# Moving the output-projection evacuation and residual add off VectorE for most batches, and folding the expert region offset into the rank matmul

A Trainium2 kernel in raw Bass, reviewed for correctness before it was run.

## The reference

~~~python
import numpy as np
import jax
import jax.numpy as jnp
def _softmax(x, axis=-1):
    return jax.nn.softmax(x, axis=axis)
def _gelu(x):
    return jax.nn.gelu(x, approximate=True)
def _silu(x):
    return jax.nn.silu(x)
def _sigmoid(x):
    return jax.nn.sigmoid(x)
def _layernorm(x, axis=-1, eps=1e-05):
    m = jnp.mean(x, axis=axis, keepdims=True)
    v = jnp.var(x, axis=axis, keepdims=True)
    return (x - m) / jnp.sqrt(v + eps)
def _scatter_add(tgt, idx, src, axis=0):
    return tgt.at[idx].add(src)
def _segment_sum(src, seg, n):
    return jax.ops.segment_sum(src, seg, n)
kernel_name = 'mk_seq_postln_d1_jaxref_r8_557d6e'
def setup_inputs(seed: int=0):
    np.random.seed(seed)
    _w = jnp.asarray
    def _L0_attn_setup():
        import math
        import jax, jax.numpy as jnp
        import numpy as np
        E = 128
        H = 16
        KVH = 8
        N_REP = H // KVH
        HD = E // H // 2
        DEPTH = 12
        LAMBDA_INIT = 0.8 - 0.6 * math.exp(-0.3 * DEPTH)
        EPS = 1e-06
        ROPE_BASE = 10000.0
        def rope_tables(T):
            inv_freq = 1.0 / ROPE_BASE ** (np.arange(0, HD, 2, dtype=np.float32) / HD)
            t = np.arange(T, dtype=np.float32)
            freqs = np.outer(t, inv_freq)
            return (jnp.asarray(np.cos(freqs)), jnp.asarray(np.sin(freqs)))
        def apply_rope(x, cos, sin):
            d = x.shape[-1] // 2
            c = cos[None, :, None, :]
            s = sin[None, :, None, :]
            x1, x2 = (x[..., :d], x[..., d:])
            return jnp.concatenate([x1 * c + x2 * s, -x1 * s + x2 * c], axis=-1)
        def causal_attn(q, k, v, scale):
            T = q.shape[1]
            mask = jnp.tril(jnp.ones((T, T), dtype=bool))
            s = jnp.einsum('bthd,bshd->bhts', q, k) * scale
            s = jnp.where(mask[None, None], s, jnp.finfo(s.dtype).min)
            p = jax.nn.softmax(s, axis=-1)
            return jnp.einsum('bhts,bshd->bthd', p, v)
        key = jax.random.key(seed)
        ks = jax.random.split(key, 10)
        s = 0.02
        return {'x': jax.random.normal(ks[0], (4, 128, E), jnp.float32), 'Wq': jax.random.normal(ks[1], (E, E), jnp.float32) * s, 'Wk': jax.random.normal(ks[2], (E, E // N_REP), jnp.float32) * s, 'Wv': jax.random.normal(ks[3], (E, E // N_REP), jnp.float32) * s, 'Wo': jax.random.normal(ks[4], (E, E), jnp.float32) * s, 'lambda_q1': jax.random.normal(ks[5], (HD,), jnp.float32) * 0.1, 'lambda_k1': jax.random.normal(ks[6], (HD,), jnp.float32) * 0.1, 'lambda_q2': jax.random.normal(ks[7], (HD,), jnp.float32) * 0.1, 'lambda_k2': jax.random.normal(ks[8], (HD,), jnp.float32) * 0.1, 'rms_w': jnp.ones((2 * HD,), jnp.float32)}
    _L0_attn_in = _L0_attn_setup()
    def _L0_ffn_setup():
        import jax, jax.numpy as jnp
        import numpy as np
        B, S, DIM, FFN, E = (4, 256, 128, 512, 8)
        key = jax.random.key(seed)
        k0, k1, k2, k3 = jax.random.split(key, 4)
        scale = 0.02
        return {'hidden_states': jax.random.normal(k0, (B, S, DIM), jnp.float32), 'router_w': jax.random.normal(k1, (DIM, E), jnp.float32) * scale, 'router_b': jnp.zeros((E,), jnp.float32), 'w1': jax.random.normal(k2, (E, DIM, 2 * FFN), jnp.float32) * scale, 'w2': jax.random.normal(k3, (E, FFN, DIM), jnp.float32) * scale}
    _L0_ffn_in = _L0_ffn_setup()
    _d = {'L0_attn_x': _L0_attn_in['x'], 'L0_attn_Wq': _L0_attn_in['Wq'], 'L0_attn_Wk': _L0_attn_in['Wk'], 'L0_attn_Wv': _L0_attn_in['Wv'], 'L0_attn_Wo': _L0_attn_in['Wo'], 'L0_attn_lambda_q1': _L0_attn_in['lambda_q1'], 'L0_attn_lambda_k1': _L0_attn_in['lambda_k1'], 'L0_attn_lambda_q2': _L0_attn_in['lambda_q2'], 'L0_attn_lambda_k2': _L0_attn_in['lambda_k2'], 'L0_attn_rms_w': _L0_attn_in['rms_w'], 'L0_ffn_router_w': _L0_ffn_in['router_w'], 'L0_ffn_router_b': _L0_ffn_in['router_b'], 'L0_ffn_w1': _L0_ffn_in['w1'], 'L0_ffn_w2': _L0_ffn_in['w2']}
    _x0 = _d['L0_attn_x']
    _d['L0_attn_x'] = jax.random.normal(jax.random.fold_in(jax.random.key(seed), 1), (8, 512, 128), dtype=_x0.dtype)
    del _x0
    return _d
def reference(L0_attn_x, L0_attn_Wq, L0_attn_Wk, L0_attn_Wv, L0_attn_Wo, L0_attn_lambda_q1, L0_attn_lambda_k1, L0_attn_lambda_q2, L0_attn_lambda_k2, L0_attn_rms_w, L0_ffn_router_w, L0_ffn_router_b, L0_ffn_w1, L0_ffn_w2):
    def _L0_attn_ref(x, Wq, Wk, Wv, Wo, lambda_q1, lambda_k1, lambda_q2, lambda_k2, rms_w):
        import math
        import jax, jax.numpy as jnp
        import numpy as np
        E = 128
        H = 16
        KVH = 8
        N_REP = H // KVH
        HD = E // H // 2
        DEPTH = 12
        LAMBDA_INIT = 0.8 - 0.6 * math.exp(-0.3 * DEPTH)
        EPS = 1e-06
        ROPE_BASE = 10000.0
        def rope_tables(T):
            inv_freq = 1.0 / ROPE_BASE ** (np.arange(0, HD, 2, dtype=np.float32) / HD)
            t = np.arange(T, dtype=np.float32)
            freqs = np.outer(t, inv_freq)
            return (jnp.asarray(np.cos(freqs)), jnp.asarray(np.sin(freqs)))
        def apply_rope(x, cos, sin):
            d = x.shape[-1] // 2
            c = cos[None, :, None, :]
            s = sin[None, :, None, :]
            x1, x2 = (x[..., :d], x[..., d:])
            return jnp.concatenate([x1 * c + x2 * s, -x1 * s + x2 * c], axis=-1)
        def causal_attn(q, k, v, scale):
            T = q.shape[1]
            mask = jnp.tril(jnp.ones((T, T), dtype=bool))
            s = jnp.einsum('bthd,bshd->bhts', q, k) * scale
            s = jnp.where(mask[None, None], s, jnp.finfo(s.dtype).min)
            p = jax.nn.softmax(s, axis=-1)
            return jnp.einsum('bhts,bshd->bthd', p, v)
        B, T, _ = x.shape
        q = (x @ Wq).reshape(B, T, 2 * H, HD)
        k = (x @ Wk).reshape(B, T, 2 * KVH, HD)
        v = (x @ Wv).reshape(B, T, KVH, 2, HD)
        cos, sin = rope_tables(T)
        q = apply_rope(q, cos, sin)
        k = apply_rope(k, cos, sin)
        q = q.reshape(B, T, H, 2, HD)
        k = k.reshape(B, T, KVH, 2, HD)
        q1, q2 = (q[:, :, :, 0], q[:, :, :, 1])
        k1, k2 = (k[:, :, :, 0], k[:, :, :, 1])
        vcat = v.reshape(B, T, KVH, 2 * HD)
        k1 = jnp.repeat(k1, N_REP, axis=2)
        k2 = jnp.repeat(k2, N_REP, axis=2)
        vcat = jnp.repeat(vcat, N_REP, axis=2)
        scale = HD ** (-0.5)
        attn1 = causal_attn(q1, k1, vcat, scale)
        attn2 = causal_attn(q2, k2, vcat, scale)
        lambda_1 = jnp.exp(jnp.sum(lambda_q1 * lambda_k1))
        lambda_2 = jnp.exp(jnp.sum(lambda_q2 * lambda_k2))
        lambda_full = lambda_1 - lambda_2 + LAMBDA_INIT
        attn = attn1 - lambda_full * attn2
        rms = jnp.sqrt(jnp.mean(attn * attn, axis=-1, keepdims=True) + EPS)
        attn = attn / rms * rms_w
        attn = attn * (1.0 - LAMBDA_INIT)
        attn = attn.reshape(B, T, H * 2 * HD)
        return attn @ Wo
    def _L0_ffn_ref(hidden_states, router_w, router_b, w1, w2):
        import jax, jax.numpy as jnp
        import numpy as np
        B, S, DIM, FFN, E = (4, 256, 128, 512, 8)
        b, s, d = hidden_states.shape
        x = hidden_states.reshape(-1, d)
        logits = x @ router_w + router_b
        route = jax.nn.softmax(logits, axis=1)
        max_prob = jnp.max(route, axis=1, keepdims=True)
        max_ind = jnp.argmax(route, axis=1)
        out = jnp.zeros_like(x)
        num_experts = w1.shape[0]
        for e in range(num_experts):
            h = x @ w1[e]
            a, g = jnp.split(h, 2, axis=1)
            y = jax.nn.silu(a) * g @ w2[e]
            out = jnp.where((max_ind == e)[:, None], y, out)
        out = out * max_prob
        return out.reshape(b, s, d)
    x = L0_attn_x
    x = _layernorm(x + _L0_attn_ref(x, L0_attn_Wq, L0_attn_Wk, L0_attn_Wv, L0_attn_Wo, L0_attn_lambda_q1, L0_attn_lambda_k1, L0_attn_lambda_q2, L0_attn_lambda_k2, L0_attn_rms_w), axis=-1)
    x = _layernorm(x + _L0_ffn_ref(x, L0_ffn_router_w, L0_ffn_router_b, L0_ffn_w1, L0_ffn_w2), axis=-1)
    return x
_drawn_inputs = setup_inputs
def setup_inputs(seed=0):
    import zlib
    import numpy as np
    out = dict(_drawn_inputs(seed))
    spreads = {'L0_attn_rms_w': (1.0, 0.6), 'L0_ffn_router_b': (0.0, 0.8)}
    factors = {'L0_attn_Wq': 3.682,
     'L0_attn_Wk': 3.663,
     'L0_attn_lambda_q1': 8.0,
     'L0_attn_lambda_k1': 8.0,
     'L0_attn_lambda_q2': 8.0,
     'L0_attn_lambda_k2': 8.0,
     'L0_ffn_router_w': 8.0,
     'L0_ffn_w1': 8.0,
     'L0_ffn_w2': 8.0}
    for name, (base, spread) in spreads.items():
        noise = np.random.default_rng([zlib.crc32(name.encode()), seed]).standard_normal(out[name].shape)
        drawn = base * np.exp(spread * noise) if base else spread * noise
        out[name] = jnp.asarray(drawn.astype(out[name].dtype))
    for name, factor in factors.items():
        out[name] = (out[name] * factor).astype(out[name].dtype)
    return out
~~~

## The kernel before

This version passed the check below.

Parts that the change does not touch are left out, as marked.

~~~python
import math
from contextlib import ExitStack
import numpy as np
import concourse.bass as bass
from concourse import mybir
F32 = mybir.dt.float32
BF16 = mybir.dt.bfloat16
U32 = mybir.dt.uint32
I32 = mybir.dt.int32
ALU = mybir.AluOpType
ACT = mybir.ActivationFunctionType
AX = mybir.AxisListType
B, T, E = 8, 512, 128
P = 128
H, KVH = 16, 8
HD = E // H // 2
NI = T // P
NX = 8
FFN = 512
NF = FFN // P
LAMBDA_INIT = 0.8 - 0.6 * math.exp(-0.3 * 12)
RMS_EPS, LN_EPS = 1e-6, 1e-5
MASKED = -1e30
BIG = 3e38
MINUS_ONES = float(np.uint32(0xBF80BF80).view(np.float32))
Q_PART = [0, 0, 0, 1, 1, 2]
K_PART = [0, 1, 2, 0, 1, 0]
TERMS = len(Q_PART)
L = 64
NB = T // L
KROWS = TERMS * HD
MAXROWS = 3
VW = 2 * HD + 1
SUPER = KVH // 2
NS = B * SUPER
CH = [0, 8, 1, 7, 2, 6, 3, 5, 4]
NC = len(CH)
NU = 2 * NC
LAG = 2
PHASES = NS + LAG
STEPS = [(0, 1), (2, 3), (3, 2), (4, 5), (5, 4), (6, 7), (7, 6), (8, 8)]
PIECES = [(0, 0, 256), (0, 256, T), (2, 448, T), (1, 64, 288), (1, 288, T), (4, 384, T), (3, 128, T), (5, 192, T),
          (6, 320, T), (7, 256, T)]
PV_AT = {3: [0], 5: [1, 2], 6: [3], 7: [4, 5], 8: [6]}
PV_TAIL_AT = {0: [7], 1: [8, 9]}
NPV = len(PIECES)
NEWTON = 15
FLOOR = 2 * HD * RMS_EPS
SLOT = 256
NSLOT = B * T // SLOT + NX - 1
NTILE = B * T // P
PAD = T + SLOT
REGION = B * T + PAD
GROUP_BATCH = [B - 3, B - 2, B - 1]
FULL = [-((NX * (SLOT - 1) - T * (b + 1)) // SLOT) for b in GROUP_BATCH[:2]]
COUNT = [FULL[0], FULL[1] - FULL[0], NSLOT - FULL[1]]
FIRST = [0, FULL[0], FULL[1]]
BLOCKS = B * T // P + NX - 1 - 2 * FULL[1]
SHORT = 2 * COUNT[2] - BLOCKS
PAIRS = COUNT[2] - SHORT
ORDER = list(range(COUNT[2]))
COLUMN = list(range(FIRST[2])) + [FIRST[2] + i for i in ORDER]
WIDE = [2] * FIRST[2] + [2 if i < PAIRS else 1 for i in ORDER]
def before(j, steps):
    return sum(steps(i) for i in range(j))
def ln_before(j):
# ... lines 67 to 71 left out
def outs_before(j, par):
    return before(j, lambda i: 16 * WIDE[i] if i % 2 == par else 0)
SORTED_ROWS = NX * REGION + PAD
RING = 4
WRING = 10
LAST = NSLOT - 2
XW = E + 2
PAIR_USES = [(2, "turn_max", 1), (4, "turn_ot", 3)]
BATCH_USES = [(6, "q", -4), (8, "q2", -4), (2, "k", -3), (6, "k2", -3), (2, "v", -2)]
FOR_DVE = ("wo", "router", "rank")
CHAIN = {"turn_attn": (8, 8), "wo": (9, 8), "norm": (10, 3), "turn_x1": (10, 8), "router": (11, 2),
         "chances": (11, 6), "rank": (12, 2), "sort": (12, 6)}
CHAIN_SHORT = {"turn_attn": (8, 2), "wo": (8, 4), "norm": (8, 5), "turn_x1": (9, 1), "router": (9, 3),
               "chances": (9, 4), "rank": (9, 6), "sort": (9, 7)}
CHAIN_USES = ["turn_attn", "wo", "turn_x1", "router", "rank"]
TAIL = [("turn_ot", NS - 1)] + [(name, B - 1) for name in CHAIN_USES]
TAIL_NO = {use: n for n, use in enumerate(TAIL)}
JOBS = {"guess": (7, 8, 3), "stats": (9, 17, 6), "choose": (11, 6, 8), "chance": (12, 0, 2),
        "place": (12, 8, 3)}
JOBS_SHORT = {"stats": (8, 9), "choose": (9, 7), "chance": (9, 12), "place": (9, 13)}
def jobs_at(g, u):
    for b in range(B - 1):
        for name, (lag, first, steps) in JOBS.items():
            if b == B - 2 and name in JOBS_SHORT:
                lag, first = JOBS_SHORT[name]
                if (SUPER * b + lag, first) == (g, u):
                    for k in range(steps):
                        yield name, b, k
            else:
                k = (g - SUPER * b - lag) * NU + u - first
                if 0 <= k < steps:
                    yield name, b, k
def chain_at(name, g, t):
    for b in range(B - 1):
        lag, slot = (CHAIN_SHORT if b == B - 2 else CHAIN)[name]
# ... lines 107 to 109 left out
def uses(g, t):
# ... lines 111 to 114 left out
    for slot, name, lag in BATCH_USES:
        b = (g - lag) // SUPER
        if slot == t and (g - lag) % SUPER == 0 and 1 <= b < B:
            found.append((name, b))
    for name in CHAIN_USES:
        b = chain_at(name, g, t)
        if b is not None:
            found.append((name, b))
    return found
def rings():
    nat, st, nat_out, st_out = {}, {}, 0, 0
    nat_at, st_at = [], []
    for g in range(PHASES):
        for t in range(NC):
            if g < NS:
                for u in (2 * t, 2 * t + 1):
# ... lines 131 to 133 left out
            if 0 <= g - LAG < NS:
                for u in (2 * t, 2 * t + 1):
                    st["exp", g - LAG, u] = len(st_at)
                    st_out += 1
                    st_at.append(st_out)
            for name, n in uses(g, t):
                if name in FOR_DVE:
                    nat[name, n] = len(nat_at)
                    nat_out += 1
                    nat_at.append(nat_out)
                else:
                    st[name, n] = len(st_at)
                    st_out += 4 if name == "v" else 1
                    st_at.append(st_out)
    return nat, st, nat_at, st_at
NAT_NO, ST_NO, NAT_OUT, ST_OUT = rings()
NAT_RING, ST_RING = 3, 4
def build(nc, xT, x, wq, wv, wo, lam, rms, router_w, router_b, w12, c_rope, c_sign, c_ident, c_mask, c_tri, c_iota,
          c_rows, c_pad, out):
    with ExitStack() as ctx:
        def sb(name, shape, dt=F32):
            return ctx.enter_context(nc.sbuf_tensor(name, shape, dt))
        def bank(name, width=512):
            return ctx.enter_context(nc.psum_tensor(name, [P, width], F32))
        def sem(name):
            return ctx.enter_context(nc.semaphore(name))
        qk_parts = nc.dram_tensor("qk_parts", (B, 2, 2, SUPER * 2, TERMS, HD // 2, 4, T), BF16).ap()
        max_rows = nc.dram_tensor("max_rows", (NS, 2, 3, 2, 2, NB, L), BF16).ap()
        x_sorted = nc.dram_tensor("x_sorted", (SORTED_ROWS, XW), F32).ap()
        rope = sb("rope", [P, 4, T])
        spread_s = sb("spread_s", [P, T + 4 * P], BF16)
        ident = sb("ident", [P, P])
        bits = sb("bits", [P, 6, P], BF16)
        ident_b = bits[:, 0, :]
        unit_h = bits[:, 1, :].rearrange("p (h m) -> p h m", h=2)
        mask_h, turned_h = (bits[:, 2 + 2 * i:4 + 2 * i, :].rearrange("p h (n t) -> p h n t", n=2) for i in range(2))
        tri = sb("tri", [P, 2, P], BF16)
        iota = sb("iota", [P, 4 * 16 + 2 * NX + NX * NX + 5 * 16 + SLOT // P + 1 + NTILE])
        wq_s = sb("wq_s", [P, 4, P])
        sign = sb("sign", [P, P])
        wv_s = sb("wv_s", [P, KVH * 2 * HD])
        wo_s = sb("wo_s", [P, P])
        wo_n = sb("wo_n", [P, P])
# ... lines 177 to 225 left out
        BT = [P, NI, NX]
# ... lines 227 to 239 left out
        NG = max(COUNT)
# ... lines 241 to 260 left out
        NL = COUNT[2]
# ... lines 262 to 277 left out
        XS = RING * SLOT // P * XW
# ... lines 279 to 358 left out
        s_silu = sem("s_silu")
        s_u = sem("s_u")
        s_y = sem("s_y")
        s_ln = sem("s_ln")
        s_rs2 = sem("s_rs2")
        s_norm = sem("s_norm")
        s_last = sem("s_last")
        s_outs = [sem("s_outs0"), sem("s_outs1")]
        block = ctx.enter_context(nc.Block())
        RT_STEPS = 12
        def wait(eng, s, n):
            if not isinstance(n, int) or n > 0:
                eng.wait_ge(s, n)
        def nat_wait(eng, no):
            if no >= NAT_RING:
                eng.wait_ge(s_nfree, NAT_OUT[no - NAT_RING])
        def st_wait(eng, no):
            if no >= ST_RING:
                eng.wait_ge(s_sfree, ST_OUT[no - ST_RING])
        def place(name, n):
            if (name, n) in TAIL_NO:
                return pv_b, s_tail, TAIL_NO[name, n], s_tfree
            if name in FOR_DVE:
                return nat_b[NAT_NO[name, n] % NAT_RING], s_nat, NAT_NO[name, n], s_nfree
            return st_b[ST_NO[name, n] % ST_RING], s_st, ST_NO[name, n], s_sfree
        def emptied(eng, name, n):
            if (name, n) in TAIL_NO:
                eng.wait_ge(s_tfree, TAIL_NO[name, n] + 1)
            elif name in FOR_DVE:
                eng.wait_ge(s_nfree, NAT_OUT[NAT_NO[name, n]])
            else:
                eng.wait_ge(s_sfree, ST_OUT[ST_NO[name, n]])
        def batch_of(g, lag):
            b = (g - lag) // SUPER
            return b if (g - lag) % SUPER == 0 and 0 <= b < B else None
        def over(a, shape, axis):
            return a.unsqueeze(axis).to_broadcast(shape)
        io_floor, io_ceil, io_j, io_row = (iota[:, 16 * i:16 * i + 16] for i in range(4))
        io_code, io_region = (iota[:, 64 + NX * i:64 + NX * i + NX] for i in range(2))
        io_upto = iota[:, 80:80 + NX * NX].rearrange("p (e f) -> p e f", e=NX)
        io_two, io_index = (iota[:, 144 + 32 * i:176 + 32 * i].rearrange("p (a k) -> p a k", a=2) for i in range(2))
        io_off = iota[:, 208:224]
        io_lane, io_p = iota[:, 224:224 + SLOT // P], iota[:, 226:227]
        io_token = iota[:, 227:227 + NTILE]
        consts = [(ident[:, :], c_ident), (wo_s[:, :], wo),
                  (lam_s[:, :, :].rearrange("p a d -> p (a d)"), lam.partition_broadcast(P)), (rms_s[:, :], rms),
                  (rw_s[:, :], router_w), (rb_s[:, :], router_b.partition_broadcast(P)),
                  (tri[:, :, :], c_tri), (iota[:, :], c_iota),
                  (row_u[:, :, :].rearrange("p j a -> p (j a)"), c_rows)]
        ALL_CONST = 16 * len(consts)
        TERMS_OF = [sorted(enumerate(parts_of), key=lambda of: of[1]) for parts_of in (Q_PART, K_PART)]
        PART_DONE = [1, 3, 4]
        ROPE_ORDER, ROPE_BANK = [0, 2, 1, 3], [2, 3, 5, 6]
        HALF = [slice(0, T // 2), slice(T // 2, T)]
        def write_part(eng, bn, a, only, done=None):
            wait(eng, s_split[a], 4 * bn + PART_DONE[only])
            for term, part in TERMS_OF[a]:
                if part == only:
                    eng.dma_start(qk_parts[bn, a, :, :, term].rearrange("f x d w t -> (f x) (d w) t"),
                                  parts[:, a, part, :]).then_inc(done or s_written[a], 16)
        def write_parts(eng, bn, a):
            for part in range(len(PART_DONE)):
                write_part(eng, bn, a, part)
        def group_of(s, r):
            return L * (s % SUPER // 2) + L // 2 * r
        def load_rows(eng, dst, s, a, done):
            for r in range(2):
                lo = group_of(s, r)
# ... lines 427 to 429 left out
        STORED = 16 * TERMS
        EARLY = 16 * K_PART.count(0)
        def written(a, batches):
            return STORED * batches - (EARLY if a and batches else 0)
        LOADED = 16 * 2
        MAXED = 16 * 2
        @block.sync
        def _(sp):
# ... lines 438 to 465 left out
            for g in range(PHASES):
                if g == 2:
                    sp.dma_start(x_sorted[NX * REGION:SORTED_ROWS, :], c_pad).then_inc(s_spare, 16)
                if g + 1 < NS:
                    operands(g + 1)
# ... lines 471 to 476 left out
                b = batch_of(g, -2)
                if b and b + 1 < B:
                    wait(sp, s_sfree, ST_OUT[ST_NO["v", b]])
                    sp.dma_start(xt_s[:, :], xT[:, b + 1]).then_inc(s_xt, 16)
                for b in range(B - 1):
                    if g == SUPER * b + (CHAIN_SHORT if b == B - 2 else CHAIN)["wo"][0] + 1:
                        emptied(sp, "wo", b)
                        sp.dma_start(xn[:, :, :], x[(b + 1) * T:(b + 2) * T, :].rearrange("(i p) d -> p i d", p=P))\
                            .then_inc(s_xn, 16)
            def weights(j):
                if j in FIRST:
                    sp.wait_ge(s_es, FIRST.index(j) + 1)
                if j == RING:
# ... lines 490 to 494 left out
            AHEAD = {RING: list(range(RING, FIRST[2])), FIRST[2]: [FIRST[2]]}
# ... lines 496 to 528 left out
        def _(pe):
# ... lines 530 to 594 left out
            def pv(s, piece):
# ... lines 596 to 612 left out
                m.then_inc(s_pv, 1)
            def project(a, bk, cols, first=False):
                if first:
                    wait(pe, s_xr, 2)
# ... lines 617 to 622 left out
                for c in range(4):
                    lo, f = 32 * c, c // 2
                    m = pe.matmul(bk[lo:lo + 32, cols], wq_s[:, 2 * a + 1, lo:lo + 32], xr[:, 2 * f + 1, cols], start=False,
                                  stop=True)
                return m
            def project_v(bk):
                for i in range(NI):
                    m = pe.matmul(bk[:, L * i:L * i + L], xt_s[:, i * P:(i + 1) * P], wv_s[:, :], start=True, stop=True)
                return m
            def use(name, n):
                bk, done, no, _ = place(name, n)
                if (name, n) in TAIL_NO:
                    wait(pe, s_tfree, no)
                elif name in FOR_DVE:
                    nat_wait(pe, no)
                else:
                    st_wait(pe, no)
                if name == "turn_max":
                    wait(pe, s_msp, 4 * (n + 1))
                    m = pe.transpose(bk[0:96, 0:P // 2].bitcast(BF16),
                                     msplit[:, :, :, :].rearrange("p c k q -> p (c k q)"), ident_b[:, :])
                elif name == "turn_ot":
                    wait(pe, s_const, ALL_CONST)
                    wait(pe, s_ot, n + 1)
# ... lines 647 to 659 left out
                elif name == "turn_x1":
                    wait(pe, s_x1, 4 * n + 4)
                    for i in range(NI):
                        m = pe.transpose(bk[:, i * P:(i + 1) * P], x1_all[:, NI * n + i, 0:E], ident[:, :])
# ... lines 664 to 669 left out
                elif name == "rank":
                    wait(pe, s_rt, RT_STEPS * n + 8)
                    own = bk[:, 0:NI * NX].rearrange("p (i e) -> p i e", i=NI)
                    pe.matmul(own, tri[:, 0, :], chosen[:, n % 2, :, :], start=True, stop=True)
                    for i in range(NI - 1):
                        shape = [P, NI - 1 - i, NX]
                        m = pe.matmul(own[:, i + 1:NI, :], tri[:, 1, :], over(chosen[:, n % 2, i, :], shape, 1),
                                      start=False, stop=True, skip_group_check=True)
                    if n:
                        m = pe.matmul(own, tri[:, 1, :], over(cnt[:, n, :], [P, NI, NX], 1), start=False, stop=True,
                                      skip_group_check=True)
                    if n in GROUP_BATCH:
                        m = pe.matmul(bk[:, NI * NX:NI * NX + NX], tri[:, 1, :], cnt[:, n + 1, :], start=True, stop=True)
                elif name == "v":
                    m = project_v(bk)
                else:
# ... lines 686 to 689 left out
            for n, i in enumerate(ROPE_ORDER):
                pe.matmul(banks[ROPE_BANK[n]][:, :], spread_s[0:12, T + P * i:T + P * i + P], spread_s[0:12, 0:T],
                          start=True, stop=True).then_inc(s_spread, 1)
            pe.wait_ge(s_wq, 16)
            for a in range(2):
                project(a, banks[a], slice(0, T), True).then_inc(s_first, 1)
            pe.wait_ge(s_wv, 16)
            project_v(banks[4]).then_inc(s_first, 1)
# ... lines 698 to 784 left out
        def _(act):
# ... lines 786 to 789 left out
            def exp(s, u):
                pos, r = u // 2, 1 - u % 2
                no = ST_NO["exp", s, u]
                wait(act, s_st, no + 1)
                if s:
                    piece = max(n for n in range(NPV) if pos in STEPS[PIECES[n][0]])
                    wait(act, s_pv, NPV * (s - 1) + piece + 1)
                nc.scalar.activation(prob[:, pos, r, :], st_b[no % ST_RING][:, :], ACT.Exp,
                                     scale=HD ** -0.5).then_inc(s_sfree, 1)
            def take_v(src, bn, done):
                for j in range(2):
                    for h in range(2):
                        nc.scalar.activation(v_aug[L * j:L * j + L, bn % 2, :, h:NB:2, VW * j:VW * j + 2 * HD],
                                             src[L * h:L * h + L, 0:NI * L]
                                             .rearrange("p (i k v) -> p k i v", k=KVH, v=2 * HD),
                                             ACT.Copy).then_inc(done, 1)
            def take(name, n):
                if name in FOR_DVE:
                    return
                bk, done, no, free = place(name, n)
                wait(act, done, no + 1)
                if name == "v":
                    wait(act, s_pv, NPV * SUPER * (n - 1))
                    take_v(bk, n, s_sfree)
                    return
                if name == "turn_max":
                    wait(act, s_mw, 32 * n)
                    dst, src = mturn[:, :], bk[0:96, 0:P // 2].bitcast(BF16)
                elif name == "turn_ot":
                    q = n % SUPER
                    if q == 0 and n:
                        wait(act, s_post, 4 * (n // SUPER - 1) + 1)
                    dst = on_s[:, :, 2 * q:2 * q + 2, :, :].rearrange("p i k r c -> p i (k r) c")
                    src = bk[:, :].rearrange("p (i t c) -> p i t c", i=NI, t=4)[:, :, :, 0:2 * VW]
                elif name == "turn_attn":
                    if n:
                        emptied(act, "wo", n - 1)
                    dst, src = dt_s[:, :], bk[:, :]
                elif name[0] in "qk":
                    a, cols = "qk".index(name[0]), HALF[len(name) - 1]
                    wait(act, s_split[a], 4 * n)
                    dst, src = rot[:, a, cols], bk[:, cols]
                else:
                    if n:
                        emptied(act, "router", n - 1)
                    dst, src = x1t[:, :], bk[:, :]
                nc.scalar.activation(dst, src, ACT.Copy).then_inc(free, 1)
            def chances(b):
                wait(act, s_rt, RT_STEPS * b + 2)
                wait(act, s_rt, RT_STEPS * (b - 1) + 9)
                nc.scalar.activation(chance[:, :, :].rearrange("p i e -> p (i e)"),
                                     less[:, :, :].rearrange("p i e -> p (i e)"), ACT.Exp).then_inc(s_rexp, 1)
            def take_ot(s):
                wait(act, s_pv, NPV * (s + 1))
                nc.scalar.activation(ot[:, :], pv_b[:, :], ACT.Copy).then_inc(s_ot, 1)
            def part(a, k):
                if k == 0:
                    wait(act, s_first, a + 1)
                wait(act, s_split[a], 2 * k)
                nc.scalar.activation(parts[:, a, k, :], (banks[a][:, :], rest[:, a, :])[k], ACT.Copy)\
                    .then_inc(s_split[a], 1)
            for n, i in enumerate(ROPE_ORDER):
                wait(act, s_xr, n + 1)
                nc.scalar.activation(rope[:, i, :], banks[ROPE_BANK[n]][:, :], ACT.Copy).then_inc(s_rows, 1)
            for a in range(2):
                for k in range(2):
                    part(a, k)
            write_part(act, 0, 1, 1)
            act.wait_ge(s_first, 3)
            act.wait_ge(s_vzero, 3)
            take_v(banks[4], 0, s_vaug)
            wait(act, s_written[0], STORED)
            load_rows(act, qd, 0, 0, s_qd[0])
            act.wait_ge(s_qd[0], LOADED)
            for dst, src in consts:
                nc.scalar.dma_start(dst, src).then_inc(s_const, 16)
            nc.scalar.dma_start(xn[:, :, :], x[0:T, :].rearrange("(i p) d -> p i d", p=P)).then_inc(s_xn, 16)
            act.wait_ge(s_lam, 2)
            nc.scalar.activation(lam_d[:, 2:4], lam_d[:, 0:2], ACT.Exp).then_inc(s_lexp, 1)
            for g in range(PHASES):
# ... lines 870 to 880 left out
            def normalise(j):
                n = j % RING
                wait(act, s_rs2, roots_before(j + 1))
                wait(act, s_outs[n % 2], outs_before(j, j % 2))
                for a in range(WIDE[j]):
                    nc.scalar.activation(ynorm[:, n % 2, a, :], ymix[:, n % 2, a, :], ACT.Identity,
                                         bias=shift2[:, n % 2, a:a + 1],
                                         scale=rstd2[:, n % 2, a:a + 1]).then_inc(s_norm, 1)
            def silu(j):
                for f in range(NF):
                    if (j, f) == (3, NF - 1):
                        chances(B - 1)
                    wait(act, s_h, NF * j + f + 1)
                    wait(act, s_u, NF * (j - 1) + f + 1)
                    nc.scalar.activation(sa[:, f, 0:P * WIDE[j]], banks[f][:, 0:P * WIDE[j]], ACT.Silu).then_inc(s_silu, 1)
            take_ot(NS - 1)
# ... lines 897 to 911 left out
        def _(pool):
# ... lines 913 to 942 left out
            def split_max(s):
# ... lines 944 to 946 left out
                if s:
                    wait(pool, s_sfree, ST_OUT[ST_NO["turn_max", s - 1]])
                nc.gpsimd.tensor_copy(msplit[:, :, 0, :], src).then_inc(s_msp, 1)
                wait(pool, s_msp, n + 1)
                nc.gpsimd.tensor_tensor(mrest[:, :, :], src, msplit[:, :, 0, :], ALU.subtract).then_inc(s_msp, 1)
                wait(pool, s_msp, n + 2)
                nc.gpsimd.tensor_copy(msplit[:, :, 1, :], mrest[:, :, :]).then_inc(s_msp, 1)
# ... lines 954 to 956 left out
            NH = NI * KVH * 2
            values = on_s[:, :, :, :, :].rearrange("p i k r (j v) -> p (i k r) j v", v=VW)
            heads = at[:, :, :].rearrange("p (n j) v -> p n j v", j=2)
            def over_total(b):
# ... lines 961 to 969 left out
                nc.gpsimd.tensor_tensor(heads[:, :, 0, :], values[:, :, 0, 0:2 * HD],
                                        over(values[:, :, 1, 2 * HD], [P, NH, 2 * HD], 2), ALU.mult).then_inc(s_low, 1)
                wait(pool, s_low, 2 * b + 1)
                nc.gpsimd.tensor_tensor(heads[:, :, 1, :], values[:, :, 1, 0:2 * HD],
                                        over(low[:, :], [P, NH, 2 * HD], 2), ALU.mult).then_inc(s_post, 1)
            def difference(b):
                wait(pool, s_post, 4 * b + 1)
# ... lines 977 to 1009 left out
                wait(pool, s_post, 4 * b + 3)
                if b:
                    wait(pool, s_sfree, ST_OUT[ST_NO["turn_attn", b - 1]])
                nc.gpsimd.tensor_tensor(dn[:, :, :], dif[:, :, :],
                                        rinv[:, :].unsqueeze(2).to_broadcast([P, NH, 2 * HD]), ALU.mult)\
                    .then_inc(s_post, 1)
            def layer_norm(b):
                wait(pool, s_bn, 8 * b + 8)
                wait(pool, s_rstd, 2 * b)
                wait(pool, s_x1, 4 * b)
                nc.gpsimd.tensor_scalar(vare[:, :], bag[:, :, 1], LN_EPS, None, ALU.add).then_inc(s_rstd, 1)
                wait(pool, s_rstd, 2 * b + 1)
                nc.gpsimd.tensor_tensor(rstd[:, :], vare[:, :], half[:, 0:NI], ALU.pow).then_inc(s_rstd, 1)
                wait(pool, s_rstd, 2 * b + 2)
                for i in range(NI):
                    nc.gpsimd.tensor_scalar(x1_all[:, NI * b + i, 0:E], res[:, i, :], bag[:, i, 0:1], rstd[:, i:i + 1],
                                            ALU.subtract, ALU.mult).then_inc(s_x1, 1)
            def sort(b):
                wait(pool, s_x1, NI * (b + 1))
                pool.wait_ge(s_zero, 3)
                wait(pool, s_rt, RT_STEPS * b + 10)
                wait(pool, s_pos, b + 1)
                if b == B - 1:
# ... lines 1033 to 1041 left out
            for g in range(PHASES):
                for t in range(NC):
# ... lines 1044 to 1058 left out
                    b = batch_of(g, 7)
                    if b is not None and t == 1:
                        square(b)
                    if b is not None and t == 5:
                        inverse_root(b)
                    if b is not None and t == 6:
                        rms_norm(b)
                    b = chain_at("norm", g, t)
                    if b is not None:
                        layer_norm(b)
                    b = chain_at("sort", g, t)
                    if b is not None:
                        sort(b)
            def scatter(j):
# ... lines 1073 to 1110 left out
        def _(dve):
            V = nc.vector
            V.memset(cnt[:, 0, :], 0.0).then_inc(s_zero, 1)
            V.memset(last[:, NX:NX + 1], 0.0).then_inc(s_zero, 1)
            V.memset(row0[:, NX:NX + 1], float(NX * REGION)).then_inc(s_mzero, 1)
            V.memset(row02[:, :, NX:NX + 1], float(NX * REGION)).then_inc(s_mzero, 1)
            def first_rest(a, k):
                wait(dve, s_split[a], 2 * k + 1)
                src, dst = ((banks[a][:, :], rest[:, a, :]), (rest[:, a, :], parts[:, a, 2, :]))[k]
                V.tensor_tensor(dst, src, parts[:, a, k, :], ALU.subtract).then_inc(s_split[a], 1)
            dve.wait_ge(s_xt, 16)
            for a in range(2):
# ... lines 1123 to 1135 left out
            NH = NI * KVH * 2
# ... lines 1137 to 1170 left out
            def pair_max(s):
                wait(dve, s_nfree, NAT_OUT[NAT_NO["max", s, NU - 1]])
                wait(dve, s_msp, 4 * (s - 2) + 2)
                V.tensor_reduce(mt[:, s % 2, :, 0, ::-1], mr[:, s % 2, :, 0:NB, 0:NB], AX.X, ALU.max).then_inc(s_mt, 1)
                V.tensor_reduce(mt[:, s % 2, :, 1, :], mr[:, s % 2, :, 1:NC, NB:2 * NB], AX.X, ALU.max).then_inc(s_mt, 1)
            def take(name, n):
                if name not in FOR_DVE:
                    return
                bk, done, no, free = place(name, n)
                wait(dve, done, no + 1)
                if name == "wo":
                    wait(dve, s_xn, 16 * (n + 1))
                    wait(dve, s_x1, 4 * n)
                    V.tensor_tensor(res[:, :, :], bk[:, :].rearrange("p (i d) -> p i d", i=NI), xn[:, :, :],
                                    ALU.add).then_inc(free, 1)
                elif name == "router":
                    wait(dve, s_rt, RT_STEPS * n)
                    V.tensor_tensor(logit[:, :, :], bk[:, :].rearrange("p (i d) -> p i d", i=NI)[:, :, 0:NX],
                                    over(rb_s[:, :], BT, 1), ALU.add).then_inc(free, 1)
                else:
                    if n in GROUP_BATCH:
                        V.tensor_copy(total[:, n - GROUP_BATCH[0], :], bk[:, NI * NX:NI * NX + NX]).then_inc(s_total, 1)
                    V.tensor_tensor(coded[:, :, :], bk[:, 0:NI * NX].rearrange("p (i e) -> p i e", i=NI),
                                    over(io_region, BT, 1), ALU.add).then_inc(free, 1)
            def stats(b, k):
                if k < NI:
                    emptied(dve, "wo", b)
                    V.bn_stats(bst[:, k, :], res[:, k, :]).then_inc(s_bn, 1)
                else:
                    wait(dve, s_bn, 8 * b + 4)
                    if k == NI:
                        dve.nop(nofuse=True)
                    for i in (2 * (k - NI), 2 * (k - NI) + 1):
                        V.bn_aggr(bag[:, i, :], bst[:, i, :]).then_inc(s_bn, 1)
            def choose(b, k):
                n, new = RT_STEPS * b, chosen[:, b % 2, :, :]
                wait(dve, s_rt, n + k)
                if k == 0:
                    emptied(dve, "router", b)
                    V.tensor_reduce(rmax[:, :], logit[:, :, :], AX.X, ALU.max).then_inc(s_rt, 1)
                elif k == 1:
                    wait(dve, s_rexp, b)
                    V.tensor_tensor(less[:, :, :], logit[:, :, :], over(rmax[:, :], BT, 2), ALU.subtract)\
                        .then_inc(s_rt, 1)
                elif k == 2:
                    V.tensor_tensor(coded[:, :, :], logit[:, :, :], over(rmax[:, :], BT, 2), ALU.is_equal)\
                        .then_inc(s_rt, 1)
                elif k == 3:
                    V.tensor_tensor(place_f[:, :, :], coded[:, :, :], over(io_code, BT, 1), ALU.mult).then_inc(s_rt, 1)
                elif k == 4:
                    V.tensor_reduce(rtop[:, :], place_f[:, :, :], AX.X, ALU.max).then_inc(s_rt, 1)
                elif k == 5:
                    V.tensor_tensor(new, place_f[:, :, :], over(rtop[:, :], BT, 2), ALU.is_equal).then_inc(s_rt, 1)
                elif k == 6:
                    V.tensor_reduce(cnt4[:, :], new.rearrange("p i e -> p e i"), AX.X, ALU.add).then_inc(s_rt, 1)
                else:
                    dve.wait_ge(s_zero, 3)
                    V.tensor_tensor(cnt[:, b + 1, :], cnt[:, b, :], cnt4[:, :], ALU.add).then_inc(s_rt, 1)
            def chance_of(b, k):
                wait(dve, s_rt, RT_STEPS * b + 8 + k)
                if k == 0:
                    wait(dve, s_rexp, b + 1)
                    V.tensor_reduce(rsum[:, :], chance[:, :, :], AX.X, ALU.add).then_inc(s_rt, 1)
                else:
                    V.reciprocal(x1_all[:, NI * b:NI * b + NI, E], rsum[:, :]).then_inc(s_rt, 1)
            def place_of(b, k):
                wait(dve, s_rt, RT_STEPS * b + 10 + k)
                if k == 0:
                    emptied(dve, "rank", b)
                    V.tensor_tensor(place_f[:, :, :], coded[:, :, :], chosen[:, b % 2, :, :], ALU.mult)\
                        .then_inc(s_rt, 1)
                elif k == 1:
                    V.tensor_reduce(pos_f[:, :], place_f[:, :, :], AX.X, ALU.add).then_inc(s_rt, 1)
                else:
                    V.tensor_copy(pos_u[:, NI * b:NI * b + NI], pos_f[:, :]).then_inc(s_pos, 1)
                    if b in GROUP_BATCH[:2]:
                        group(GROUP_BATCH.index(b))
            def job(name, b, k):
                if name == "guess":
                    first_guess(b, k)
                elif name == "stats":
# ... lines 1252 to 1357 left out
            def last_difference():
# ... lines 1359 to 1362 left out
                V.scalar_tensor_tensor(heads[:, :, 1, :], values[:, :, 1, 0:2 * HD], lam_n[:, 0:1],
                                       over(values[:, :, 0, 2 * HD], per_head, 2), ALU.mult, ALU.mult).then_inc(s_post, 1)
                wait(dve, s_floor, 3 * b7)
                V.tensor_tensor(both[:, :], values[:, :, 0, 2 * HD], values[:, :, 1, 2 * HD], ALU.mult)\
# ... lines 1367 to 1408 left out
            def last_norm():
                wait(dve, s_rstd, 2 * B)
                for i in range(NI):
                    V.tensor_scalar(x1_all[:, NI * b7 + i, 0:E], res[:, i, :], bag[:, i, 0:1], rstd[:, i:i + 1],
                                    ALU.subtract, ALU.mult).then_inc(s_x1, 1)
            def take_x(j):
                wait(dve, s_xturn, j + 1)
# ... lines 1416 to 1441 left out
            def last_rows_out(j):
# ... lines 1443 to 1445 left out
                V.tensor_scalar(ynorm[:, par, 0, :], ymix[:, par, 0, :], bag2[:, par, 0, 0:1], rstd2[:, par, 0:1],
                                ALU.subtract, ALU.mult).then_inc(s_last, 1)
            def gate(j, blocks=range(NF), turn_next=True):
                for f in blocks:
                    if f == NF - 1 and turn_next and j + 1 < NSLOT:
# ... lines 1451 to 1500 left out
def kernel(L0_attn_x, L0_attn_Wq, L0_attn_Wk, L0_attn_Wv, L0_attn_Wo, L0_attn_lambda_q1, L0_attn_lambda_k1,
# ... lines 1502 to 1523 left out
    to_rows = np.repeat(np.tile(np.eye(4), (3, 1)), P, 1).astype(ml_dtypes.bfloat16)
# ... lines 1525 to 1543 left out
    arrays = {
# ... lines 1545 to 1548 left out
        "rms": np.tile(np.asarray(L0_attn_rms_w), H)[:, None],
        "router_w": np.asarray(L0_ffn_router_w), "router_b": np.asarray(L0_ffn_router_b),
        "w12": np.concatenate([np.asarray(L0_ffn_w1), w2.reshape(NX, NF, P, E).transpose(0, 2, 1, 3)
                               .reshape(NX, P, NF * E)], 2).reshape(NX * P, 3 * FFN),
        "c_rope": np.concatenate([np.concatenate([high, middle, low]), to_rows], 1),
        "c_sign": np.broadcast_to(sign, (P, P)).astype(f), "c_ident": np.eye(P, dtype=f),
        "c_mask": np.concatenate([np.eye(P)[:, None], unit, causal, turned], 1).astype(ml_dtypes.bfloat16),
        "c_tri": np.stack([before, np.ones((P, P), f)], 1).astype(ml_dtypes.bfloat16), "c_iota": iota,
        "c_rows": spare.astype(np.uint32),
        "c_pad": np.zeros((PAD, XW), f),
    }
    arrays = {"in_" + k: np.ascontiguousarray(v) for k, v in arrays.items()}
    nc = bacc.Bacc("TRN2", target_bir_lowering=False, num_devices=1)
    args = [nc.dram_tensor(k, v.shape, mybir.dt.from_np(v.dtype), kind="ExternalInput").ap()
            for k, v in arrays.items()]
    args.append(nc.dram_tensor("out_dram", (B * T + NSLOT * SLOT, E), F32, kind="ExternalOutput").ap())
# ... lines 1565 to 1568 left out
~~~

## The change

The change takes work off VectorE. For batches 0 to 5, ScalarE copies the `wo` product out of a score-ring bank into `res`, GpSimd adds `xn` in place, and VectorE's `stats` job runs slightly later behind a new semaphore `s_res`. The last two batches keep the direct VectorE path. In the routing part, TensorE adds the region offset `e * REGION` inside the `rank` accumulation, so VectorE multiplies by `chosen` straight from PSUM and the `place` job drops from three steps to two.

~~~diff
--- before.py
+++ after.py
@@ -77,18 +77,18 @@
 LAST = NSLOT - 2
 XW = E + 2
 PAIR_USES = [(2, "turn_max", 1), (4, "turn_ot", 3)]
 BATCH_USES = [(6, "q", -4), (8, "q2", -4), (2, "k", -3), (6, "k2", -3), (2, "v", -2)]
-FOR_DVE = ("wo", "router", "rank")
+FOR_DVE = ("router", "rank")
 CHAIN = {"turn_attn": (8, 8), "wo": (9, 8), "norm": (10, 3), "turn_x1": (10, 8), "router": (11, 2),
          "chances": (11, 6), "rank": (12, 2), "sort": (12, 6)}
 CHAIN_SHORT = {"turn_attn": (8, 2), "wo": (8, 4), "norm": (8, 5), "turn_x1": (9, 1), "router": (9, 3),
                "chances": (9, 4), "rank": (9, 6), "sort": (9, 7)}
 CHAIN_USES = ["turn_attn", "wo", "turn_x1", "router", "rank"]
 TAIL = [("turn_ot", NS - 1)] + [(name, B - 1) for name in CHAIN_USES]
 TAIL_NO = {use: n for n, use in enumerate(TAIL)}
-JOBS = {"guess": (7, 8, 3), "stats": (9, 17, 6), "choose": (11, 6, 8), "chance": (12, 0, 2),
-        "place": (12, 8, 3)}
+JOBS = {"guess": (7, 8, 3), "stats": (10, 3, 6), "choose": (11, 6, 8), "chance": (12, 0, 2),
+        "place": (12, 8, 2)}
 JOBS_SHORT = {"stats": (8, 9), "choose": (9, 7), "chance": (9, 12), "place": (9, 13)}
 def jobs_at(g, u):
     for b in range(B - 1):
         for name, (lag, first, steps) in JOBS.items():
@@ -120,8 +120,10 @@
         b = chain_at(name, g, t)
         if b is not None:
             found.append((name, b))
     return found
+def for_dve(name, n):
+    return name in FOR_DVE or name == "wo" and n >= B - 2
 def rings():
     nat, st, nat_out, st_out = {}, {}, 0, 0
     nat_at, st_at = [], []
     for g in range(PHASES):
@@ -136,9 +138,9 @@
                     st["exp", g - LAG, u] = len(st_at)
                     st_out += 1
                     st_at.append(st_out)
             for name, n in uses(g, t):
-                if name in FOR_DVE:
+                if for_dve(name, n):
                     nat[name, n] = len(nat_at)
                     nat_out += 1
                     nat_at.append(nat_out)
                 else:
@@ -166,9 +168,11 @@
         bits = sb("bits", [P, 6, P], BF16)
         ident_b = bits[:, 0, :]
         unit_h = bits[:, 1, :].rearrange("p (h m) -> p h m", h=2)
         mask_h, turned_h = (bits[:, 2 + 2 * i:4 + 2 * i, :].rearrange("p h (n t) -> p h n t", n=2) for i in range(2))
-        tri = sb("tri", [P, 2, P], BF16)
+        tri_s = sb("tri_s", [P, 2 * P + NX], BF16)
+        tri = tri_s[:, 0:2 * P].rearrange("p (a m) -> p a m", a=2)
+        regions = tri_s[:, 2 * P:]
         iota = sb("iota", [P, 4 * 16 + 2 * NX + NX * NX + 5 * 16 + SLOT // P + 1 + NTILE])
         wq_s = sb("wq_s", [P, 4, P])
         sign = sb("sign", [P, P])
         wv_s = sb("wv_s", [P, KVH * 2 * HD])
@@ -361,12 +365,13 @@
         s_y = sem("s_y")
         s_ln = sem("s_ln")
         s_rs2 = sem("s_rs2")
         s_norm = sem("s_norm")
+        s_res = sem("s_res")
         s_last = sem("s_last")
         s_outs = [sem("s_outs0"), sem("s_outs1")]
         block = ctx.enter_context(nc.Block())
-        RT_STEPS = 12
+        RT_STEPS = 11
         def wait(eng, s, n):
             if not isinstance(n, int) or n > 0:
                 eng.wait_ge(s, n)
         def nat_wait(eng, no):
@@ -377,18 +382,23 @@
                 eng.wait_ge(s_sfree, ST_OUT[no - ST_RING])
         def place(name, n):
             if (name, n) in TAIL_NO:
                 return pv_b, s_tail, TAIL_NO[name, n], s_tfree
-            if name in FOR_DVE:
+            if for_dve(name, n):
                 return nat_b[NAT_NO[name, n] % NAT_RING], s_nat, NAT_NO[name, n], s_nfree
             return st_b[ST_NO[name, n] % ST_RING], s_st, ST_NO[name, n], s_sfree
         def emptied(eng, name, n):
             if (name, n) in TAIL_NO:
                 eng.wait_ge(s_tfree, TAIL_NO[name, n] + 1)
-            elif name in FOR_DVE:
+            elif for_dve(name, n):
                 eng.wait_ge(s_nfree, NAT_OUT[NAT_NO[name, n]])
             else:
                 eng.wait_ge(s_sfree, ST_OUT[ST_NO[name, n]])
+        def whole(eng, b):
+            if for_dve("wo", b):
+                emptied(eng, "wo", b)
+            else:
+                eng.wait_ge(s_res, b + 1)
         def batch_of(g, lag):
             b = (g - lag) // SUPER
             return b if (g - lag) % SUPER == 0 and 0 <= b < B else None
         def over(a, shape, axis):
@@ -402,9 +412,9 @@
         io_token = iota[:, 227:227 + NTILE]
         consts = [(ident[:, :], c_ident), (wo_s[:, :], wo),
                   (lam_s[:, :, :].rearrange("p a d -> p (a d)"), lam.partition_broadcast(P)), (rms_s[:, :], rms),
                   (rw_s[:, :], router_w), (rb_s[:, :], router_b.partition_broadcast(P)),
-                  (tri[:, :, :], c_tri), (iota[:, :], c_iota),
+                  (tri_s[:, :], c_tri), (iota[:, :], c_iota),
                   (row_u[:, :, :].rearrange("p j a -> p (j a)"), c_rows)]
         ALL_CONST = 16 * len(consts)
         TERMS_OF = [sorted(enumerate(parts_of), key=lambda of: of[1]) for parts_of in (Q_PART, K_PART)]
         PART_DONE = [1, 3, 4]
@@ -479,9 +489,9 @@
                     wait(sp, s_sfree, ST_OUT[ST_NO["v", b]])
                     sp.dma_start(xt_s[:, :], xT[:, b + 1]).then_inc(s_xt, 16)
                 for b in range(B - 1):
                     if g == SUPER * b + (CHAIN_SHORT if b == B - 2 else CHAIN)["wo"][0] + 1:
-                        emptied(sp, "wo", b)
+                        whole(sp, b)
                         sp.dma_start(xn[:, :, :], x[(b + 1) * T:(b + 2) * T, :].rearrange("(i p) d -> p i d", p=P))\
                             .then_inc(s_xn, 16)
             def weights(j):
                 if j in FIRST:
@@ -632,9 +642,9 @@
             def use(name, n):
                 bk, done, no, _ = place(name, n)
                 if (name, n) in TAIL_NO:
                     wait(pe, s_tfree, no)
-                elif name in FOR_DVE:
+                elif for_dve(name, n):
                     nat_wait(pe, no)
                 else:
                     st_wait(pe, no)
                 if name == "turn_max":
@@ -674,8 +684,10 @@
                     for i in range(NI - 1):
                         shape = [P, NI - 1 - i, NX]
                         m = pe.matmul(own[:, i + 1:NI, :], tri[:, 1, :], over(chosen[:, n % 2, i, :], shape, 1),
                                       start=False, stop=True, skip_group_check=True)
+                    m = pe.matmul(own, tri[:, 1, :], over(regions, [P, NI, NX], 1), start=False, stop=True,
+                                  skip_group_check=True)
                     if n:
                         m = pe.matmul(own, tri[:, 1, :], over(cnt[:, n, :], [P, NI, NX], 1), start=False, stop=True,
                                       skip_group_check=True)
                     if n in GROUP_BATCH:
@@ -803,9 +815,9 @@
                                              src[L * h:L * h + L, 0:NI * L]
                                              .rearrange("p (i k v) -> p k i v", k=KVH, v=2 * HD),
                                              ACT.Copy).then_inc(done, 1)
             def take(name, n):
-                if name in FOR_DVE:
+                if for_dve(name, n):
                     return
                 bk, done, no, free = place(name, n)
                 wait(act, done, no + 1)
                 if name == "v":
@@ -824,8 +836,11 @@
                 elif name == "turn_attn":
                     if n:
                         emptied(act, "wo", n - 1)
                     dst, src = dt_s[:, :], bk[:, :]
+                elif name == "wo":
+                    wait(act, s_x1, 4 * n)
+                    dst, src = res[:, :, :], bk[:, :].rearrange("p (i d) -> p i d", i=NI)
                 elif name[0] in "qk":
                     a, cols = "qk".index(name[0]), HALF[len(name) - 1]
                     wait(act, s_split[a], 4 * n)
                     dst, src = rot[:, a, cols], bk[:, cols]
@@ -1012,8 +1027,12 @@
                     wait(pool, s_sfree, ST_OUT[ST_NO["turn_attn", b - 1]])
                 nc.gpsimd.tensor_tensor(dn[:, :, :], dif[:, :, :],
                                         rinv[:, :].unsqueeze(2).to_broadcast([P, NH, 2 * HD]), ALU.mult)\
                     .then_inc(s_post, 1)
+            def add_x(b):
+                emptied(pool, "wo", b)
+                wait(pool, s_xn, 16 * (b + 1))
+                nc.gpsimd.tensor_tensor(res[:, :, :], res[:, :, :], xn[:, :, :], ALU.add).then_inc(s_res, 1)
             def layer_norm(b):
                 wait(pool, s_bn, 8 * b + 8)
                 wait(pool, s_rstd, 2 * b)
                 wait(pool, s_x1, 4 * b)
@@ -1062,8 +1081,11 @@
                     if b is not None and t == 5:
                         inverse_root(b)
                     if b is not None and t == 6:
                         rms_norm(b)
+                    b = chain_at("wo", g, t)
+                    if b is not None and not for_dve("wo", b):
+                        add_x(b)
                     b = chain_at("norm", g, t)
                     if b is not None:
                         layer_norm(b)
                     b = chain_at("sort", g, t)
@@ -1173,9 +1195,9 @@
                 wait(dve, s_msp, 4 * (s - 2) + 2)
                 V.tensor_reduce(mt[:, s % 2, :, 0, ::-1], mr[:, s % 2, :, 0:NB, 0:NB], AX.X, ALU.max).then_inc(s_mt, 1)
                 V.tensor_reduce(mt[:, s % 2, :, 1, :], mr[:, s % 2, :, 1:NC, NB:2 * NB], AX.X, ALU.max).then_inc(s_mt, 1)
             def take(name, n):
-                if name not in FOR_DVE:
+                if not for_dve(name, n):
                     return
                 bk, done, no, free = place(name, n)
                 wait(dve, done, no + 1)
                 if name == "wo":
@@ -1189,13 +1211,13 @@
                                     over(rb_s[:, :], BT, 1), ALU.add).then_inc(free, 1)
                 else:
                     if n in GROUP_BATCH:
                         V.tensor_copy(total[:, n - GROUP_BATCH[0], :], bk[:, NI * NX:NI * NX + NX]).then_inc(s_total, 1)
-                    V.tensor_tensor(coded[:, :, :], bk[:, 0:NI * NX].rearrange("p (i e) -> p i e", i=NI),
-                                    over(io_region, BT, 1), ALU.add).then_inc(free, 1)
+                    V.tensor_tensor(place_f[:, :, :], bk[:, 0:NI * NX].rearrange("p (i e) -> p i e", i=NI),
+                                    chosen[:, n % 2, :, :], ALU.mult).then_inc(free, 1)
             def stats(b, k):
                 if k < NI:
-                    emptied(dve, "wo", b)
+                    whole(dve, b)
                     V.bn_stats(bst[:, k, :], res[:, k, :]).then_inc(s_bn, 1)
                 else:
                     wait(dve, s_bn, 8 * b + 4)
                     if k == NI:
@@ -1236,11 +1258,8 @@
             def place_of(b, k):
                 wait(dve, s_rt, RT_STEPS * b + 10 + k)
                 if k == 0:
                     emptied(dve, "rank", b)
-                    V.tensor_tensor(place_f[:, :, :], coded[:, :, :], chosen[:, b % 2, :, :], ALU.mult)\
-                        .then_inc(s_rt, 1)
-                elif k == 1:
                     V.tensor_reduce(pos_f[:, :], place_f[:, :, :], AX.X, ALU.add).then_inc(s_rt, 1)
                 else:
                     V.tensor_copy(pos_u[:, NI * b:NI * b + NI], pos_f[:, :]).then_inc(s_pos, 1)
                     if b in GROUP_BATCH[:2]:
@@ -1552,9 +1571,11 @@
                                .reshape(NX, P, NF * E)], 2).reshape(NX * P, 3 * FFN),
         "c_rope": np.concatenate([np.concatenate([high, middle, low]), to_rows], 1),
         "c_sign": np.broadcast_to(sign, (P, P)).astype(f), "c_ident": np.eye(P, dtype=f),
         "c_mask": np.concatenate([np.eye(P)[:, None], unit, causal, turned], 1).astype(ml_dtypes.bfloat16),
-        "c_tri": np.stack([before, np.ones((P, P), f)], 1).astype(ml_dtypes.bfloat16), "c_iota": iota,
+        "c_tri": np.concatenate([before, np.ones((P, P), f), np.broadcast_to(np.arange(NX, dtype=f) * (REGION // P), (P, NX))],
+                                1).astype(ml_dtypes.bfloat16),
+        "c_iota": iota,
         "c_rows": spare.astype(np.uint32),
         "c_pad": np.zeros((PAD, XW), f),
     }
     arrays = {"in_" + k: np.ascontiguousarray(v) for k, v in arrays.items()}
~~~

## The check

The check is the build for the chip, then a run in the instruction-level simulator with its race detector on. The run must end, and the outputs must be finite and agree with the reference within bounds. The ways it can end:

A. it passes
B. a data race: two accesses to the same memory (SBUF, PSUM or DRAM) that nothing orders, a PSUM bank conflict among them
C. a semaphore race: a wait that different increments can meet, or an increment or clear that is not ordered with a wait and can change what the wait sees
D. deadlock or hang: instructions wait on each other for ever, whether the build finds the cycle, the simulator stops, or the run times out
E. NaN or inf turns up in an output or on the way
F. wrong values: finite, but they differ from the reference by more than the check allows
G. a read of memory that was never written or still holds another tile's data, or an access out of bounds
H. the build refuses the kernel: no space, an operand or instruction that the hardware rules do not allow, or a check of the builder such as low-precision accumulation
I. the chip stops the program with an error

## The review, before the run

**`res` (highest traffic).** For n < 6 ScalarE writes it after `wait(act, s_x1, 4 * n)`. That means `layer_norm(n-1)` has read it, and that in turn waited for `s_bn` 8(n-1)+8, so the old `stats` are finished too. GpSimd's `add_x` waits `emptied(pool, "wo", b)` and `s_xn` 16(b+1). VectorE's `bn_stats` waits `s_res` b+1, with one increment per batch and a single producer. `layer_norm(b)` is ordered through `s_bn`. `bst` and `bag` reuse is covered by the same chain. Batch 6 goes back to VectorE behind `s_x1` 24. Safe.

**`xn`.** The reload uses `whole(sp, b)`, which is `s_res` for b ≤ 5 and the VectorE release for b = 6. `emptied` there would not itself have waited for the add. Safe.

**`dt_s`.** `emptied(act, "wo", n - 1)` now waits on ScalarE's own earlier `s_sfree`. For n up to 6, `wo` n-1 is at phase 4n+5 and `turn_attn` n at 4n+8, so the wait is already met in program order.

**Rings.** `rings()`, `place`, `emptied`, `use` and both `take` functions all switch to `for_dve`. `wo` adds one to `st_out` and ScalarE increments `free` once. `wo` for batches 6 and 7 stays with VectorE, and `("wo", 7)` is still caught first by `TAIL_NO`. Banks stay at 3 + 4 + 1 = 8.

**`s_rt`.** The steps are 8 (choose) + 2 (chance) + 1 (place reduce) = 11 = `RT_STEPS`. `place_of` k=0 waits 11b+10 and raises it to 11b+11; k=1 waits 11b+11. `choose(b+1)` starts at 11(b+1), so it follows the read of `place_f`.

**`place_f`.** `take("rank")` overwrites it. TensorE's rank waited `RT_STEPS * n + 8`, past choose's last read, and `place_of` waits for the release. `chosen` is ordered by the same path.

**Offset numerics.** `REGION` = 4096 + 768 = 4864 = 38·128. The bf16 constants are 0, 38, …, 266; 266 = 2·133 fits eight significand bits, so all are exact. The sum over 128 ones gives e·4864, at most 34048, exact in fp32. The added matmul has `start=False` after a `start=True` over the same columns, so it accumulates, as the Trainium skill's PSUM page describes. The later `start=True` for the totals comes after the whole sum is complete. This assumes `io_region` was e·REGION, which fits `row0` and `x_sorted`.

**Layout.** `c_tri` becomes [128, 264], `tri` is a view of its first 256 columns, and `consts` loads all of `tri_s`. The concatenation keeps `before` first. The cost is 16 more bytes per partition and one more semaphore.

**Deadlock.** `add_x(b)` sits at phase 4b+9, slot 8 and needs ScalarE's `wo` there, which needs TensorE up to that slot and `s_x1` from GpSimd's `layer_norm(b-1)`, earlier, at phase 4b+6. VectorE stats start at phase 4b+10, u=3, later than that.

GpSimd's `layer_norm` at slot 3 of phase 4b+10 now waits for VectorE u=8, where it used to wait for u=4. VectorE's u=8 needs TensorE slot 4, which lies past `turn_max` at slot 2, which needs `split_max(g-1)`. There is no cycle as long as `split_max` comes before the norm in GpSimd's phase. Its call is in elided lines ahead of the norm in the loop body, and its consumer at slot 2 argues for an early slot. `turn_x1` at slot 8 is after all of this.

**Batch 6.** `JOBS_SHORT` takes its step count from `JOBS`, so place is two steps at phase 33, u=13, after rank at slot 6.

**Least trusted.** The unshown VectorE tail for batch 7 must run exactly two `place_of` steps. A literal third step would wait `s_rt` ≥ 89 when only 88 arrive, and hang. The `JOBS` step field makes a generic loop likely. The stretched `layer_norm` wait is second.

A 0.77, B 0.04, C 0.01, D 0.11, E 0.01, F 0.03, G 0.01, H 0.02, I 0.00

Forecast: A.

## The result

The version passed the check. It also gave the right result on a Trainium2 chip.

## Which parts matter

Each of these was run through the same check:

- the change without its part at lines 807 to 1066 (from `if name in FOR_DVE:`) of the kernel before: deadlocked ("DeadlockException: Deadlock detected! / simulate(): machine quiescent with 51 timeline(s) still parked — deadlock: /   core 0 I-15162: parked on SemWait { wait: SyncWait { sync_type: semaphore, id: 142, ant_name: Some("s_st"), wait_mode: sem_ge_imm, wait_value: Some(186), wait_reg: None }, receive_overhead_ns: 4 }")
- the change without its part at lines 1177 to 1556 (from `if name not in FOR_DVE:`) of the kernel before: was refused by the build ("AssertionError: in_.size() = 32768, out.size() = 33792 in_.shape = (128, 2, 128), out.shape = (128, 264) /   line 1587, in kernel: build(nc, *args) /   line 796, in build: @block.scalar")

## Why

**`res` and the new semaphore.** For batches 0 to 5, three engines touch `res`, in four steps.
- ScalarE writes it after `wait(act, s_x1, 4 * n)`, so the previous norm has finished reading.
- GpSimd adds in place after `emptied(pool, "wo", b)`.
- VectorE's `stats` waits in `whole(dve, b)` for `s_res` b + 1.
- GpSimd's `layer_norm` waits `s_bn` 8b + 8.

The first left-out run bears on this. Lines 807 to 1066 hold ScalarE's `wo` branch and `add_x` with its call, the only code shown that raises `s_res`. In code order, ScalarE takes `wo` 0 at phase 9, slot 8. GpSimd's add should follow. VectorE's first `stats` comes at phase 10, u = 3. With the add gone, VectorE waits there for an increment that never comes.

The printed waiter needs `s_st` at 186, so it takes ring use 185. Assume the left-out lines give one `turn_max` per phase from 1 and one `turn_ot` per phase from 3. Phases 0 to 9 then hold 2 + 3 + 20 + 20 + 22 + 22 + 21 + 20 + 23 + 23 = 176 uses, and number 185 is the exp with u = 7 in phase 10, just past VectorE's stop. ScalarE thus waits for a TensorE product. TensorE probably waits for a bank that VectorE frees, but that link is inferred: one of 51 parked timelines is printed.

**`xn`.** Sync reloads it after `whole(sp, b)`. With `emptied(sp, "wo", b)` kept, that wait alone would cover only ScalarE's copy, not GpSimd's read. With `emptied` kept in `stats`, VectorE could read `res` before the add (not run).

**Routing counts.** Eight choose, two chance and one place increment make 11, which is `RT_STEPS`. With 12 kept, batch 1 would wait for 12 where only 11 had arrived (not run).

**`place_f`.** VectorE now writes it from the rank bank. TensorE's rank waits `RT_STEPS * n + 8`, after `choose` last read it. `choose(b+1)` starts at 11(b + 1), after the place reduce.

**Offset.** `REGION` is 4864 = 38 · 128. The constants 0, 38, …, 266 are exact in bf16, and 128 ones bring them to e · 4864. At 39 per expert, 7 · 39 = 273 would round to an even neighbour and move expert 7 by 128 rows (not run). The added matmul has `start=False`. The total's later `start=True` comes after the sum is complete, so clearing bits then does no harm: per the Trainium skill, "PSUM — Partial Sum Buffer", that clear touches bits and not data.

**Constant layout.** The second left-out run stops in the build: 32768 elements of `c_tri` against 33792 of `tri_s`. It shows that the host array and the tile must change together. It says nothing about VectorE's other edits in that part, since the build stopped first.

**Not settled.** The order of `split_max` before the norm in GpSimd's phase and the step count of batch 7's place sit in left-out lines. The pass shows only that both work. Whether the change saves time is not shown.

## On a chip

A simulator pass leaves open whether the orderings and values hold on silicon; the result states that this version also gave the right result on a Trainium2 chip. How many runs that covers, and whether moving the add to GpSimd pays, nothing shown says.

## The review in hindsight

The forecast was right. The deciding step was to follow `res` and `xn` through every reader and see that sync and VectorE wait through `whole`. The count of 11 for `s_rt` and the exactness of 266 in bf16 closed two further risks.

One statement is too wide. For `dt_s` it said that `emptied(act, "wo", n - 1)` "now waits on ScalarE's own earlier `s_sfree`". For n = 7 the earlier use is `wo` 6, which `for_dve` leaves with VectorE, so that wait is on `s_nfree`, as before the change. `dt_s` is still safe, because the helper chooses the semaphore.

The 0.11 on a hang was put mainly on batch 7's place steps and the longer `layer_norm` wait; the pass shows that neither hangs.

## What to carry to other kernels

When one step is split over two engines, "bank emptied" no longer means "result complete": look at every old wait on the release and decide which of the two it needs. Check that the new semaphore has a producer on every trip that has a waiter; with the producing part left out, this kernel deadlocked. When a constant tile grows, compare its element count with the host array's, since the build refused the mismatch here.
